# A change to a kernel

A Trainium2 kernel in Tile. Each change is traced through the code before it is run; then its result is given, and at the end why.

## The kernel

This version passes the check below. Parts that the changes do not touch are left out, as marked.

~~~python
from contextlib import ExitStack
import concourse.bass as bass
import concourse.tile as tile
from concourse import mybir
from concourse._compat import with_exitstack
F32 = mybir.dt.float32
BF = mybir.dt.bfloat16
I32 = mybir.dt.int32
AF = mybir.ActivationFunctionType
ALU = mybir.AluOpType
AX = mybir.AxisListType
PSUM = bass.MemoryType.PSUM
DRAM = bass.MemoryType.DRAM
HEADS = 8
# ... lines 15 to 20 left out
def general_path(ctx: ExitStack, tc: tile.TileContext, x, src, dst, edge_attr,
                              edge_weight, Wq, bq, Wk, bk, Wv, bv, Wo, bo, lam, out):
    nc = tc.nc
    N, F = x.shape
    E = src.shape[0]
    P = 128
    NH = -(-N // P)
    NREST = N - (NH - 1) * P
    NPART, NFIN = 14, 7
# ... lines 30 to 32 left out
    B = 4
# ... lines 34 to 52 left out
    nc.vector.tensor_scalar(ident_hi, ident, float(P), None, op0=ALU.mult)
# ... lines 54 to 57 left out
    slots = consts.tile([P, P], BF, name="slots")
    nc.gpsimd.iota(slots, pattern=[[1, P]], base=0, channel_multiplier=0,
                   allow_small_or_imprecise_dtypes=True)
# ... lines 61 to 69 left out
    def node_rows(t, lo, hi):
        return t[lo * P:hi * P, :].rearrange("(h p) f -> p h f", p=P)
    nc.vector.memset(x_sb[:, NH - 1, :], 0.0)
    for lo in range(0, NH, NPART):
        hi = min(lo + NPART, NH - 1)
        nc.sync.dma_start(x_sb[:, lo:hi, :], node_rows(x, lo, hi))
# ... lines 76 to 87 left out
    with tc.tile_pool(name="wload", bufs=2) as wload, \
            tc.tile_pool(name="wps", bufs=2, space=PSUM) as wps:
        for w, to in ((Wq, wqv[:, 0, :]), (Wv, wqv[:, 1, :]), (Wk, wk), (Wo, wo)):
            w_in = wload.tile([P, F], F32, name="w_in")
            nc.sync.dma_start(w_in, w)
            w_ps = wps.tile([P, F], F32, name="w_ps")
            nc.tensor.transpose(w_ps, w_in, ident)
            nc.scalar.copy(to, w_ps)
# ... lines 96 to 105 left out
    with tc.tile_pool(name="prep", bufs=1) as prep:
# ... lines 107 to 135 left out
    with tc.tile_pool(name="node", bufs=2) as node, \
            tc.tile_pool(name="node_ps", bufs=2, space=PSUM) as node_ps, \
            tc.tile_pool(name="hist", bufs=4) as hist, \
            tc.tile_pool(name="hist_ps", bufs=1, space=PSUM) as hist_ps:
        for lo in range(0, NH, NPART):
# ... lines 141 to 149 left out
            for i in range(NPART):
# ... lines 151 to 153 left out
                h_ps = node_ps.tile([P, P], F32, name="h_ps")
                nc.tensor.transpose(h_ps, h, ident)
                hT = node.tile([P, P], F32, name="hT", bufs=3)
                nc.scalar.activation(hT, h_ps, AF.Relu)
                qv_ps = node_ps.tile([P, 2, F], F32, name="qv_ps")
                nc.tensor.matmul(qv_ps, ones, bqv, start=True, stop=False)
                nc.tensor.matmul(qv_ps, hT, wqv, start=False, stop=True)
                nc.scalar.copy(q_sb[:, i, :], qv_ps[:, 0, :])
                nc.scalar.copy(v_sb[:, lo + i, :], qv_ps[:, 1, :])
# ... lines 163 to 176 left out
        before = hist.tile([P, 1], F32, name="before", bufs=1)
        nc.vector.tensor_copy(before, before_ps)
        nc.vector.tensor_scalar(end, upto, before, None, op0=ALU.add)
        nc.vector.tensor_sub(start, end, degree)
    def to_rows(pool, at, shape, name):
        p = shape[0]
        a = pool.tile([P] + shape[1:], I32, name=name + "_a")
        b = pool.tile([P] + shape[1:], I32, name=name + "_b")
        c = pool.tile([P] + shape[1:], I32, name=name + "_c")
        nc.vector.tensor_scalar(a[:p], at, P - 1, 4, op0=ALU.bitwise_and, op1=ALU.logical_shift_left)
        nc.vector.tensor_scalar(b[:p], at, 7, C - 1, op0=ALU.logical_shift_right, op1=ALU.bitwise_and)
        nc.vector.tensor_scalar(c[:p], at, 11, 11, op0=ALU.logical_shift_right,
                                op1=ALU.logical_shift_left)
        nc.vector.tensor_tensor(a[:p], a[:p], b[:p], op=ALU.bitwise_or)
        nc.vector.tensor_tensor(a[:p], a[:p], c[:p], op=ALU.bitwise_or)
        return a
    with tc.tile_pool(name="work", bufs=3) as work, \
            tc.tile_pool(name="tables", bufs=3) as tables, \
            tc.tile_pool(name="edge_ps", bufs=1, space=PSUM) as edge_ps:
        whole = edge_attr[:J * P, :].rearrange("(p j) f -> p j f", p=P)
        table = start
        for j, nb, p in groups:
            ea = work.tile([P, B, F], F32, name="ea", bufs=4)
# ... lines 200 to 203 left out
            qq = work.tile([P, B, 2, F], F32, name="qq", bufs=4)
# ... lines 205 to 209 left out
            oh_lo, oh_hi = one_hots(work, j, nb, p)
# ... lines 211 to 221 left out
            loT = work.tile([P, B, P], F32, name="loT", bufs=2)
            nc.scalar.copy(loT[:, :nb, :p], loT_ps[:, :nb, :p])
            first_ps = edge_ps.tile([P, B, NH], F32, name="first_ps")
            nexts = tables.tile([P, B, NH], F32, name="nexts")
            at = work.tile([P, 2, B], F32, name="at")
            for b in range(nb):
# ... lines 228 to 230 left out
                same = work.tile([P, P], F32, name="same", bufs=2)
# ... lines 232 to 235 left out
            for b in range(nb):
                own = work.tile([P, NH], F32, name="own", bufs=2)
# ... lines 238 to 240 left out
            place = work.tile([P, B], I32, name="place")
            nc.vector.tensor_add(place[:p, :nb], at[:p, 0, :nb], at[:p, 1, :nb])
            row = to_rows(work, place[:p, :nb], [p, nb], "row")
# ... lines 244 to 246 left out
            eT = work.tile([P, B, P], F32, name="eT", bufs=2)
            nc.scalar.copy(eT[:, :nb, :p], eT_ps[:, :nb, :p])
            k_ps = edge_ps.tile([P, B, F], F32, name="k_ps", bufs=2)
            nc.tensor.matmul(k_ps[:p, :nb, :], ones[:, :p], bk_row[:, :nb, :], start=True, stop=False)
            for b in range(nb):
                nc.tensor.matmul(k_ps[:p, b, :], eT[:, b, :p], wk, start=False, stop=(b == nb - 1))
            prod = work.tile([P, B, 3, F], F32, name="prod", bufs=2)
            nc.vector.tensor_mul(prod[:p, :nb, 0:2, :], qq[:p, :nb, :, :],
                                 k_ps[:p, :nb, None, :].to_broadcast([p, nb, 2, F]))
            nc.vector.tensor_mul(prod[:p, :nb, 2, :], qq[:p, :nb, 0, :], qq[:p, :nb, 1, :])
            line = work.tile([P, B, R], F32, name="line")
# ... lines 258 to 260 left out
            nc.scalar.copy(line[:p, :nb, ATT], att[:p, j:j + nb])
            nc.scalar.copy(line[:p, :nb, DST:],
# ... lines 263 to 270 left out
    W = 512
    NB = W // P
    lists = ordered.rearrange("(g s e c) r -> s e g (c r)", g=4, s=NS, e=P)
    kept = states.rearrange("(g s e c) r -> s e g c r", g=4, s=NS, e=P)
    with tc.tile_pool(name="scan", bufs=2) as scan, \
            tc.tile_pool(name="scan_ps", bufs=2, space=PSUM) as scan_ps, \
            tc.tile_pool(name="back_ps", bufs=2, space=PSUM) as back_ps:
        last_d, last_m, last_den, last_num = None, None, None, None
        for s in range(NS):
            ls = scan.tile([P, 4, C, R], F32, name="ls", bufs=3)
            nc.sync.dma_start(ls.rearrange("p g c r -> p g (c r)"), lists[s])
            for c0 in range(0, C, NB):
# ... lines 283 to 302 left out
                else:
                    nc.scalar.copy(d[:, 0:1], last_d)
                    nc.scalar.copy(m[:, 0:1], last_m)
                nc.scalar.copy(d[:, 1:], d_ps)
# ... lines 307 to 330 left out
                for i, t in enumerate((m[:, 1:], den, num)):
# ... lines 332 to 335 left out
                    nc.scalar.copy(ts[:, :, :, i, :].rearrange("p g b r -> p b g r"), t_ps)
                nc.sync.dma_start(kept[s, :, :, c0:c0 + NB, :].rearrange("e g c r -> e g (c r)"),
                                  ts.rearrange("p g b i r -> p g (b i r)"))
    with tc.tile_pool(name="ends", bufs=1) as ends, \
            tc.tile_pool(name="fin", bufs=2) as fin, \
            tc.tile_pool(name="fin_ps", bufs=2, space=PSUM) as fin_ps:
# ... lines 342 to 344 left out
        some = ends.tile([P, NH], F32, name="some")
        nc.vector.tensor_scalar(some, degree, 0.0, None, op0=ALU.is_gt)
# ... lines 347 to 355 left out
        rows = to_rows(ends, spot, [P, 4, NH], "rows")
        for lo in range(0, NH, NFIN):
            st = fin.tile([P, NFIN, 4, 3 * R], F32, name="st", bufs=3)
            for i in range(NFIN):
                for g in range(4):
                    nc.gpsimd.indirect_dma_start(
                        out=st[:, i, g, :], out_offset=None, in_=states,
                        in_offset=bass.IndirectOffsetOnAxis(ap=rows[:, g, lo + i:lo + i + 1], axis=0))
# ... lines 364 to 399 left out
            for i in range(0, NFIN, B):
# ... lines 401 to 404 left out
                hT = fin.tile([P, B, P], F32, name="hT")
                nc.scalar.copy(hT[:, :nb], h_ps[:, :nb])
                o_ps = fin_ps.tile([P, B, F], F32, name="o_ps")
                nc.tensor.matmul(o_ps[:, :nb, :], ones, bo_row[:, :nb, :], start=True, stop=False)
                for b in range(nb):
                    nc.tensor.matmul(o_ps[:, b, :], hT[:, b, :], wo, start=False, stop=(b == nb - 1))
                o = fin.tile([P, B, F], F32, name="o")
                nc.scalar.copy(o[:, :nb], o_ps[:, :nb])
# ... lines 413 to 415 left out
            hi = min(lo + NFIN, NH - 1)
            nc.sync.dma_start(node_rows(out, lo, hi), y[:, :hi - lo, :])
# ... lines 418 to 420 left out
def ordered_path(ctx: ExitStack, tc: tile.TileContext, flag, x, src, dst, edge_attr, edge_weight,
                 Wq, bq, Wk, bk, Wv, bv, Wo, bo, lam, out):
    nc = tc.nc
    N, F = x.shape
    E = src.shape[0]
    P = 128
    NI = -(-N // P)
    NP = P * NI
    BE, JN = 512, 4
    NB = -(-E // BE)
    S = 5
    T = (NB + S - 1) // S
    G = T - 1
    RB = 4
    RW = NB // RB
    RC = RB * BE
    EL = E - (NB - 1) * BE
    assert S * G + 1 == NB and NB % RB == 0 and EL % JN == 0
    W = 42
    K3 = 3 * W
    H3 = 3 * HEADS
    R = S * H3
    HEAD = 64
    NU, CU = NI // 2, 7
# ... lines 445 to 454 left out
        of = parts_of(u)
        t = -(-(UN * (u + 1) + NEAR - START * of[0]) // RATE)
        return t + 2 if len(of) == 1 and t < T else None
    def first_use(g):
        lo, hi = g * JN * P, (g + 1) * JN * P
        return min((t for t in range(G) for s in range(S)
                    if START * s + RATE * t - NEAR < hi and START * s + RATE * t + NEAR + W > lo),
# ... lines 462 to 475 left out
    FB = HEAD + BE
    far_d = dram.tile([(NB + 1) * FB], BF, name="far_d")
    sums = [dram.tile([NP, 2, 2 * H3], F32, name=f"sums{i}") for i in range(S)]
    pinned = {}
    def pin(inst):
        engine = str(inst.ins.engine)
        if engine in pinned:
            tc.add_manual_dep(inst.ins, pinned[engine], mybir.DependencyInfo(
                mybir.DependencyClass.NoSync, mybir.DependencyReason.DATA), reason="in order")
        pinned[engine] = inst.ins.name
        return inst
    consts = ctx.enter_context(tc.tile_pool(name="consts", bufs=1))
    jp = consts.tile([P, P], I32, name="jp")
    pin(nc.gpsimd.iota(jp, pattern=[[1, P]], base=0, channel_multiplier=-1))
    ident = consts.tile([P, P], F32, name="ident")
    pin(nc.vector.tensor_scalar(ident, jp, 0.0, None, op0=ALU.is_equal))
# ... lines 492 to 500 left out
    pin(nc.gpsimd.iota(threes, pattern=[[3, W]], base=0, channel_multiplier=-1,
                   allow_small_or_imprecise_dtypes=True))
    nc.vector.tensor_scalar(threes, threes, 0.0, None, op0=ALU.is_le)
    nc.vector.tensor_reduce(third, threes, AX.X, ALU.add)
    before = consts.tile([P, 1], F32, name="before")
# ... lines 506 to 519 left out
    blank = jp.bitcast(F32)[:, :2 * 2 * H3]
# ... lines 521 to 528 left out
    for to in ends_t:
# ... lines 530 to 536 left out
    ends_ab = consts.tile([P, REST * JN, 2, 2 * H3], F32, name="ends_ab")
# ... lines 538 to 543 left out
    gath = edges.enter_context(tc.tile_pool(name="gath", bufs=QQ))
    load = edges.enter_context(tc.tile_pool(name="load", bufs=2))
    sources = {}
    def load_sources(t, of=slice(0, S)):
# ... lines 548 to 559 left out
        lo = t if t < G else t - 1
        return lo, slice(0, S * G) if t < G else slice(1, S * G + 1)
    def fetch(t):
        if t >= T:
            return
        at, part = block_rows(t)
# ... lines 566 to 570 left out
        if t % 2 == 0:
# ... lines 572 to 574 left out
            of = bass.AP(far_d.tensor, far_d.offset + lo, [[G * FB, S], [0, H3], [1, n * FB]])
            pin(nc.sync.dma_start(fars[t // 2][:, :n].rearrange("r b f -> r (b f)"), of))
        far = fars[t // 2][:, t % 2]
        to = [mybir.EngineType.SP] if t < G - 1 else [mybir.EngineType.SP, mybir.EngineType.Activation]
# ... lines 579 to 585 left out
    def fetch_rows(t, of=range(S)):
# ... lines 587 to 610 left out
    def gather(g, held=None):
        if g < end:
            qq = qqs[g] = firsts[g] if g < FIRST else gath.tile([P, JN, F], F32, name="qq")
            for j in range(JN):
                rows = pin(nc.gpsimd.indirect_dma_start(
# ... lines 616 to 619 left out
                if held is not None:
                    tc.add_manual_dep(rows.ins, held, mybir.DependencyInfo(
# ... lines 622 to 633 left out
        at = s * G * BE
# ... lines 635 to 645 left out
    def gather_few():
        rows = gath.tile([P, JN, F], F32, name="qq")[:2 * EL]
        few["q"], few["ea"] = rows[:EL, 0:2, :], rows[:EL, 2, :]
        pin(nc.sync.dma_start(few["ea"], edge_attr[end * BE:, :]))
        pin(nc.gpsimd.indirect_dma_start(
            out=rows[:, 0, :], out_offset=None, in_=q_table,
            in_offset=bass.IndirectOffsetOnAxis(ap=few["i"], axis=0)))
        return rows
    def part_few(rows):
        pin(nc.sync.dma_start(rows[:EL, 1, :], rows[EL:, 0, :]))
# ... lines 656 to 658 left out
        to = to.rearrange("p (u k) f -> p u (k f)", k=2)
# ... lines 660 to 677 left out
        pin(nc.scalar.activation(of, sq, AF.Sqrt, bias=eps, scale=1.0 / F))
# ... lines 679 to 682 left out
    with tc.tile_pool(name="prep", bufs=1) as prep, \
            tc.tile_pool(name="node", bufs=2) as node, \
            tc.tile_pool(name="prep_ps", bufs=2, space=PSUM) as prep_ps, \
            tc.tile_pool(name="node_ps", bufs=3, space=PSUM) as node_ps:
# ... lines 687 to 702 left out
        def load_x(of):
            for g, n in of:
                n = len(range(g * JN, min(NI, (g + n) * JN)))
                nodes_in(xq[:, g * JN:g * JN + n, :], g * 2, n // 2, nc.sync)
        load_x(runs[:1])
        load_sources(0, slice(1, S))
        pin(nc.sync.dma_start(w_in[:, 0, :], Wq))
        load_x(runs[1:2])
        load_x(runs[2:8])
        load_sources(1)
        load_x(runs[8:])
# ... lines 714 to 736 left out
        def turn_edges(of, to, which=range(RB)):
# ... lines 738 to 747 left out
            return prep.tile([P, RC], BF, name="of", tag="of")[:RW]
        due = places.bitcast(F32)
        pin(nc.gpsimd.iota(due, pattern=[[RATE, T], [START, S]], base=0, channel_multiplier=0,
                           allow_small_or_imprecise_dtypes=True))
        def near_due():
            offset = prep.tile([1, T, S], F32, name="offset", tag="terms")
# ... lines 754 to 759 left out
        def cast_dst():
            pin(nc.scalar.copy(dst_f, dst_r))
# ... lines 762 to 782 left out
        def store_far():
            rows = far_d[:NB * FB].rearrange("(r a e) -> r a e", a=RB, e=FB)
            pin(nc.sync.dma_start(rows[:, :, HEAD:], got["cuts"].rearrange("r (a e) -> r a e", a=RB)))
            pin(nc.sync.dma_start(rows[:, :, :HEAD], got["heads"]))
# ... lines 787 to 789 left out
        def turn_w(i, to):
            w_ps = prep_ps.tile([P, F], F32, name="t_ps")
            pin(nc.tensor.transpose(w_ps, w_in[:, i, :], ident))
            pin(nc.scalar.copy(to, w_ps))
# ... lines 794 to 812 left out
        def turn_h(p):
            n = len(tiles_of(p))
            h_ps = node_ps.tile([P, JN, P], F32, name="h_ps")
            for b, i in enumerate(tiles_of(p)):
                pin(nc.tensor.transpose(h_ps[:, b, :], xq[:, i, :], ident))
            hT = hTs[p] = node.tile([P, JN, P], F32, name="hT", bufs=2)
            pin(nc.scalar.copy(hT[:, :n], h_ps[:, :n]))
        def nodes_q(p):
            n, g = len(tiles_of(p)), order[p]
            q_ps = node_ps.tile([P, JN, F], F32, name="q_ps")
# ... lines 823 to 833 left out
        def term_1(i):
            q3s[i] = node.tile([P, JN, 3, F], BF, name="q3", bufs=2)
            pin(nc.scalar.copy(q3s[i][:, :, 0, :], q_of(i)))
        def term_2(i):
            rest = rests[i] = prep_ps.tile([P, JN, F], F32, name="t_ps")
            pin(nc.tensor.matmul(rest, ident, q_of(i), start=True, stop=False))
            pin(nc.tensor.matmul(rest, minus_b, q3s[i][:, :, 0, :], start=False, stop=True))
            pin(nc.scalar.copy(q3s[i][:, :, 1, :], rest))
# ... lines 842 to 848 left out
        raw["hT"], raw["q"] = {}, {}
        def raw_measure(lo, hi, g):
# ... lines 851 to 854 left out
            if g == hi - 1:
                n = (hi - lo) * JN
                of, by = [raw[k][:, lo:hi, :].rearrange("p g j -> p (g j)") for k in ("inv", "shift")]
# ... lines 858 to 862 left out
        def raw_turn(g):
            h_ps = node_ps.tile([P, JN, P], F32, name="h_ps")
            for j in range(JN):
                pin(nc.tensor.transpose(h_ps[:, j, :], qqs[g][:, j, :], ident))
            hT = raw["hT"][g] = node.tile([P, JN, P], F32, name="hT", bufs=2)
            pin(nc.scalar.copy(hT, h_ps))
        def raw_product(g):
            q_ps = raw["q"][g] = node_ps.tile([P, JN, F], F32, name="q_ps")
            for j in range(JN):
                pin(nc.tensor.matmul(q_ps[:, j, :], raw["hT"][g][:, j, :], wq, start=(j == 0),
# ... lines 873 to 881 left out
        def beside(turn, *of):
            side.setdefault(turn, []).append(of)
# ... lines 884 to 892 left out
        for lo, turn in ((0, 7), (4, 11), (8, 15), (12, 20)):
            for g in range(lo, lo + 4):
                beside(turn + g - lo, raw_measure, lo, lo + 4, g)
            beside(turn + 4, raw_root)
            beside(turn + 5, raw_invert)
# ... lines 898 to 902 left out
        def aside(turn):
            for of in side.pop(turn, []):
# ... lines 905 to 910 left out
        def measure(n):
            for at in range(done[0], min(done[0] + n, NI)):
                lo, hi = parts[0]
                if at == lo:
                    now["tiles"] = node.tile([P, 20, 6], F32, name="stats", bufs=1)
                pin(nc.vector.bn_stats(now["tiles"][:, at - lo, :], row_of(at)))
                if at == hi - 1:
                    measured.append(sum_up(node, now["tiles"][:, :hi - lo], hi - lo, inv[:, lo:hi], shift[:, lo:hi]))
# ... lines 919 to 928 left out
        for g in range(-2, GN):
# ... lines 930 to 940 left out
            for of in range(RAW):
                turn = (5 * of - 30) // 4
                if max(turn, -2) == g:
# ... lines 944 to 950 left out
        for turn in range(GN, GN + 2):
            aside(turn)
        assert not side
    fin = ctx.enter_context(tc.tile_pool(name="fin", bufs=2))
    def unit_in(to, u):
        to = to.rearrange("p k f -> p (k f)")
# ... lines 957 to 964 left out
    def scores_of(ab, score):
        den, num = ab[:, :, 0, 0:H3], ab[:, :, 0, H3:]
        pin(nc.vector.tensor_scalar(den, den, 1e-30, None, op0=ALU.max))
        pin(nc.vector.reciprocal(den, den))
        pin(nc.vector.tensor_mul(num, num, den))
        pin(nc.vector.tensor_reduce(score, num.rearrange("p n (i h) -> p n h i", i=3), AX.X, ALU.add))
    class Nodes:
        def __init__(self, of):
            self.of = of
            self.n = 2 * len(of)
            self.h = self.hT = None
        def load_x(self, to=None):
            self.x = fin.tile([P, JN, F], F32, name="x_in", bufs=5) if to is None else to
            for i, u in enumerate(self.of):
                unit_in(self.x[:, 2 * i:2 * i + 2, :], u)
        def load_sums(self, to=None, more=None):
            self.ab = fin.tile([P, JN, 2, 2 * H3], F32, name="ab", bufs=3) if to is None else to
            for i, u in enumerate(self.of):
                both = slice(2 * i, 2 * i + 2)
                pin(nc.sync.dma_start(self.ab[:, both].rearrange("p k i c -> p k (i c)"),
                                      sums[parts_of(u)[0]][u * UN:(u + 1) * UN].rearrange(
                                          "(p k) i c -> p k (i c)", p=P)))
        def load_last(self, to, q, which):
            of = [u for u in self.of if len(parts_of(u)) > which]
            if of:
                s, i = parts_of(of[0])[which], self.of.index(of[0])
                assert all(parts_of(u)[which] == s for u in of) and of == self.of[i:i + len(of)]
                pin(q.dma_start(
                    to[:, 2 * i:2 * (i + len(of))].rearrange("p (u k) i c -> p u (k i c)", k=2),
                    sums[s][of[0] * UN:(of[0] + len(of)) * UN].rearrange(
                        "(u p k) i c -> p u (k i c)", p=P, k=2)))
        def normalize(self, lo, hi):
            if lo == 0 and self.h is None:
                self.h = fin.tile([P, JN, F], F32, name="h", bufs=4)
            for b in range(lo, min(hi, self.n)):
                n = column(2 * self.of[b // 2] + b % 2)
                pin(nc.scalar.activation(self.h[:, b, :], self.x[:, b, :], AF.Relu,
                                         bias=shift[:, n:n + 1], scale=inv[:, n:n + 1]))
        def scores(self):
            n = self.n
# ... lines 1005 to 1016 stand in the diff
            if bias is not None:
                self.begin_product(to, bias)
            for b in range(self.n):
                pin(nc.tensor.matmul(to[:, b, :], self.hT[:, b, :], w, start=False,
                                     stop=(b == self.n - 1)))
        def project_v(self, to):
            self.held = to
            self.product(to, bv3, wv)
        def keep_v(self, to):
            self.product(to, bv3, wv)
            self.held = self.h[:, :self.n]
            pin(nc.scalar.copy(self.held, to[:, :self.n]))
        def weigh(self, to):
            pin(nc.vector.tensor_mul(
                self.h[:, :self.n, :].rearrange("p n (h d) -> p (n h) d", d=DIM),
                to[:, :self.n, :].rearrange("p n (h d) -> p (n h) d", d=DIM),
                self.score[:, :self.n, :].rearrange("p n h -> p (n h)")[:, :, None]
                .to_broadcast([P, self.n * HEADS, DIM])))
        def project_o(self, to, begun=False):
            n = self.n
            self.product(to, None if begun else bo3, wo)
            o = self.h[:, :n]
            self.held = to
            pin(nc.scalar.activation(o, to[:, :n], AF.Copy, scale=SLOPE))
        def add_x(self, engine):
            n, to = self.n, self.held
            o, y = self.h[:, :n], self.x[:, :n]
            large = to[:, :n] if engine is nc.vector else o
            pin(nc.vector.tensor_max(large, o, to[:, :n]))
            pin(engine.tensor_add(y, large, y))
        def store(self, q=nc.sync):
            for i, u in enumerate(self.of):
                y = self.x[:, 2 * i:2 * i + 2, :].rearrange("p k f -> p (k f)")
                if u < NU - 1:
                    pin(q.dma_start(units(out, u, 1, F)[:, 0, :], y))
                else:
                    pin(q.dma_start(out[u * UN:, :].rearrange("(p k) f -> p (k f)", k=2),
                                    y[:LAST, :]))
    pairs, todo = {}, sorted((stored_at(u), u) for u in range(NU) if stored_at(u) is not None)
    for t in range(0, T - 1, 2):
        if len(todo) > 1 and todo[1][0] <= t:
            pairs[t] = Nodes([todo.pop(0)[1], todo.pop(0)[1]])
    rest, left = [], sorted([u for _, u in todo] + [u for u in range(NU) if stored_at(u) is None])
    while left:
        n = 2 if len(left) > 1 and left[1] == left[0] + 1 else 1
        rest.append(Nodes(left[:n]))
        left = left[n:]
    rest.sort(key=lambda of: -of.n)
    with tc.tile_pool(name="work", bufs=2) as work, \
            tc.tile_pool(name="scan", bufs=2) as scan, \
            tc.tile_pool(name="ps", bufs=1, space=PSUM) as ps:
        ks, eTs, qds, q_ps, lTs = {}, {}, {}, {}, {}
        def turn(g):
            eT_ps = ps.tile([P, JN, P], F32, name="eT_ps", bufs=1)
            for j in range(JN):
                pin(nc.tensor.transpose(eT_ps[:, j, :], eas[g][:, j * F:(j + 1) * F], ident))
            eT = work.tile([P, JN, P], F32, name="eT", bufs=3)
            pin(nc.scalar.copy(eT, eT_ps))
            eTs[g] = eT
        def project(g):
            k_ps = ks[g] = ps.tile([P, JN, F], F32, name="k_ps", bufs=2)
            for j in range(JN):
                pin(nc.tensor.matmul(k_ps[:, j, :], eTs[g][:, j, :], wk, start=(j == 0), stop=False))
            pin(nc.tensor.matmul(k_ps, ones3, bk3, start=False, stop=True))
            del eTs[g]
        def spread_q(g):
            s, d = g % S, st[g // S]
            qd_ps = q_ps[g] = ps.tile([P, JN, F], F32, name="qd_ps", bufs=2)
            for j in range(JN):
                pin(nc.tensor.matmul(qd_ps[:, j, :], ohs[g][:, j * P:(j + 1) * P],
                                     d["win"][:, s, :], start=(j == 0), stop=(j == JN - 1)))
            qds[g] = work.tile([P, JN, F], F32, name="qd")
            pin(nc.scalar.copy(qds[g], qd_ps))
            del ohs[g]
        def logits(g):
            s, t = g % S, g // S
            if s == 0:
                lTs[t] = scan.tile([P, JN, S, H3], F32, name="lT", bufs=4)
            prod = work.tile([P, JN, 3, F], F32, name="prod", bufs=1)
# ... lines 1096 to 1103 left out
        assert len(rest) <= REST
# ... lines 1105 to 1112 left out
        def small(shape, name):
            return ps.tile(shape, F32, name=name, tag="small", bufs=3)
        l_end = scan.tile([R, HEAD], F32, name="l_end", bufs=1)
        nc.vector.memset(l_end, 0.0)
        def turn_logits(t):
            l_ps = small([R, P, JN], "l_ps")
# ... lines 1119 to 1122 left out
        def turn_head(t):
            n = HEAD // JN
            h_ps = small([R, n, JN], "h_ps")
# ... lines 1126 to 1129 left out
            if t == 0:
                l_few = scan.tile([R, HEAD], F32, name="l_few", bufs=1)
                pin(nc.scalar.copy(l_few, st[t]["l_head"]))
                pin(nc.sync.dma_start(l_end[:R - H3, :], l_few[H3:, :]))
        def logits_few():
            eT_ps = small([P, EL], "few_ps")
            pin(nc.tensor.transpose(eT_ps, few["ea"], ident[:EL, :EL]))
            eT = scan.tile([P, EL], F32, name="few_eT", bufs=1)
            pin(nc.scalar.copy(eT, eT_ps))
            k_ps = small([EL, F], "few_ps")
            pin(nc.tensor.matmul(k_ps, ones3[:, :EL], b3[:, 1, :], start=True, stop=False))
            pin(nc.tensor.matmul(k_ps, eT, wk, start=False, stop=True))
            prod = work.tile([P, JN, 3, F], F32, name="prod", bufs=1)[:EL, 0]
            for i in range(2):
                pin(nc.vector.tensor_mul(prod[:, 2 * i, :], few["q"][:, i, :], k_ps))
            pin(nc.vector.tensor_mul(prod[:, 1, :], few["q"][:, 0, :], few["q"][:, 1, :]))
            l = scan.tile([EL, H3], F32, name="few_l", bufs=1)
            pin(nc.vector.tensor_reduce(l, prod.rearrange("p i (h d) -> p (i h) d", d=DIM), AX.X,
                                        ALU.add))
            l_ps = small([H3, EL], "few_ps")
            pin(nc.tensor.transpose(l_ps, l, ident[:EL, :EL]))
            lT = scan.tile([H3, EL], F32, name="few_lT", bufs=1)
            pin(nc.scalar.copy(lT, l_ps))
            pin(nc.sync.dma_start(l_end[R - H3:, :EL], lT))
        def scan_here(t):
# ... lines 1155 to 1159 left out
            pin(nc.scalar.copy(last["u"], u[:, BE - 1:]))
# ... lines 1161 to 1189 left out
        def turn_max(t):
            d = st[t]
            if t == G:
                d["mT"] = small([HEAD, R], "m_ps")
                pin(nc.tensor.transpose(d["mT"], d["m"], ident[:R, :R]))
                return
            m_ps = d["mT"] = small([P, JN, R], "m_ps")
            for j in range(JN):
                pin(nc.tensor.transpose(m_ps[:, j, :], d["m"][:, j::JN], ident[:R, :R]))
        def powers(t):
            d = st[t]
            if t < G:
                mT = d["mT"].rearrange("p j (s c) -> p j s c", s=S)
                back = work.tile([P, JN, S, 2, H3], F32, name="back")
# ... lines 1204 to 1209 left out
            else:
                back = fin.tile([P, JN, F], F32, name="x_in", bufs=5).rearrange("p j f -> p (j f)")
                back = back[:HEAD, :S * 2 * H3].rearrange("p (s i c) -> p s i c", s=S, i=2)
# ... lines 1213 to 1215 left out
        def weigh_powers(t):
            back = st[t]["weigh"]
            if t == G:
                pin(nc.vector.tensor_mul(back[:, :, 1, :], back[:, :, 0, :],
                                         att_g[:, :, None].to_broadcast([HEAD, S, H3])))
                return
            at, part = block_rows(t)
            att = st[t].get("att", att_t[:, part, :].rearrange("p (s b) j -> p j s b", b=G)[:, :, :, at:at + 1])
            pin(nc.vector.tensor_mul(back[:, :, :, 1, :], back[:, :, :, 0, :],
                                     att.to_broadcast([P, JN, S, H3])))
        def select(t):
            at, part = block_rows(t)
            of = rel_d[part].rearrange("(s b) (j p) -> s b j p", b=G, j=JN)[:, at, :, :]
            if t == G:
                pin(nc.sync.dma_start(ends_t[3][1:, :].rearrange("s (j p) -> s j p", j=JN), of[:, :, :HP]))
            else:
                pin(nc.sync.dma_start(ends_t[t % 2 if t < G - 1 else 2][1:, :], of))
        def show_ends(t):
            sel = st[t]["sel"] = work.tile([P, JN, S, W], F32, name="sel", bufs=3)
            if t == G:
                of = sel[:HEAD, 0]
                d = small([HEAD, S, W], "d_ps")
                pin(nc.tensor.matmul(d.rearrange("p s w -> p (s w)"), ends_t[3],
                                     shows_g.rearrange("k s w -> k (s w)"), start=True, stop=True))
                pin(nc.scalar.activation(of, d, AF.Abs))
                pin(nc.scalar.activation(of, of, AF.Relu, bias=1.0, scale=-1.0))
                return
            for i in range(0, JN, 2):
                bank = small([P, JN * F], "d_ps")
                d = bank[:, :2 * S * W].rearrange("p (j s w) -> p j s w", j=2, s=S)
                pin(nc.tensor.matmul(bank[:, :2 * S * W], ends_t[t % 2 if t < G - 1 else 2],
                                     shows[:, i:i + 2].rearrange("k j s w -> k (j s w)"),
                                     start=True, stop=True))
                if i and t < G - 3:
                    at, part = block_rows(t)
                    att = bank[:, 2 * S * W:2 * S * W + JN * S].rearrange("p (j s) -> p j s", j=JN)
                    st[t]["att"] = att[:, :, :, None]
                    pin(nc.tensor.matmul(att, ident, att_t[:, part, :].rearrange("p (s b) j -> p j s b", b=G)
                                         [:, :, :, at], start=True, stop=True))
                pin(nc.scalar.activation(sel[:, i:i + 2], d, AF.Abs))
            pin(nc.scalar.activation(sel, sel, AF.Relu, bias=1.0, scale=-1.0))
        def to_rows(t, copy=nc.scalar.copy):
            d = st[t]
            n, js = (P, JN) if t < G else (HEAD, 1)
            rows = work.tile([P, S, 2 * H3], F32, name="rows", bufs=3)
            if t < G - 2:
                w_ps = small([3 * W, S, 2 * H3], "w_ps")
                for lo, hi in ((0, 3), (3, S)):
                    for j in range(JN):
                        pin(nc.tensor.matmul(w_ps[:(hi - lo) * W, lo:hi].rearrange("p s c -> p (s c)"),
                                             d["sel"][:n, j, lo:hi, :].rearrange("p s w -> p (s w)"),
                                             d["back"][j][:n, lo:hi].rearrange("p s i c -> p (s i c)"),
                                             start=(j == 0), stop=(j == JN - 1)))
                for lo, hi in ((0, 3), (3, S)):
# ... lines 1270 to 1276 stand in the diff
                                         d["back"][j][:n, s].rearrange("p i c -> p (i c)"),
                                         start=(s == 0 and j == 0), stop=(s == S - 1 and j == js - 1)))
            pin(copy(rows[:W, :S], w_ps))
            d["rows"] = [rows[:W, s, :] for s in range(S)]
        def put_rows(t, of=range(S), q=nc.sync):
            for s in of:
                first = 1 if t == 0 and s > 0 else 0
                upto = 1 if t == T - 1 and s < S - 1 else W
                pin(q.dma_start(
                    sums[s][first:NP][bass.ds(base_v[t][s], upto - first), t % 2, :],
                    st[t]["rows"][s][first:upto, :]))
            if S - 1 in of:
                del st[t], base_v[t]
        def later(f, t, *more):
            if 0 <= t < T:
                f(t, *more)
        def nodes_before(t, s):
# ... lines 1294 to 1316 stand in the diff
                new.turn(small([P, JN, P], "node_ps"))
            if new and not even and s == 4:
                new.weigh(new.held)
            if old and even and s == (1 if t < T else 2):
                old.turn(small([P, JN, P], "node_ps"))
            if old and even and s == 4:
                old.add_x(nc.vector)
            if old and not even and s == 0:
                old.store()
        starts = (0, 1, 3, 4, 6)
        assert len(rest) <= len(starts)
        late, turned = {}, {2: (0, 1), 5: (2, 3), 7: (4,)}
        def halves(n=2):
            return [gath.tile([P, JN, F], F32, name="qq") for _ in range(n)]
        def begin_rest(at):
            if at in turned:
                late.update(zip(turned[at], halves(len(turned[at]))))
            for r, (of, begin) in enumerate(zip(rest, starts)):
                if at == begin:
                    to, of.h = halves()
                    of.load_x(to)
                if at == begin + 2:
                    of.normalize(0, 4)
                if at == begin + 3:
                    of.hT = late[r]
                    of.turn(small([P, JN, P], "node_ps"))
                if at == begin + 4:
                    of.keep_v(small([P, JN, F], "node_ps"))
            if at == 6:
                for of in rest:
                    of.more = None
                    two = [i for i, u in enumerate(of.of) if len(parts_of(u)) > 1]
                    if two:
                        of.both = slice(2 * two[0], 2 * two[-1] + 2)
                        more = gath.tile([P, JN, F], F32, name="qq").rearrange("p j f -> p (j f)")
                        of.more = more[:, :of.n * 4 * H3].rearrange(
                            "p (k i c) -> p k i c", k=of.n, i=2)
                        of.load_last(of.more, nc.sync, 1)
        parts_q = {}
        def load_q(g):
            n = min(JN, NI - g * JN)
            of = parts_q[g] = work.tile([P, JN, F], F32, name="q_in", bufs=1)[:, :n]
            pin(nc.sync.dma_start(of.rearrange("p (u k) f -> p u (k f)", k=2),
                                  units(q_table, g * 2, n // 2, F)))
        def first_term(g):
            of = parts_q[g]
            n = of.shape[1]
            q3 = work.tile([P, JN, 3, F], BF, name="q3", bufs=1)[:, :n]
            pin(nc.scalar.copy(q3[:, :, 0, :], of))
            parts_q[g] = of, q3
        def other_terms(g):
            of, q3 = parts_q[g]
            n = of.shape[1]
            rest = small([P, JN, F], "rest_ps")[:, :n]
            parts_q[g] = of, q3, rest
            pin(nc.tensor.matmul(rest, ident, of, start=True, stop=False))
            pin(nc.tensor.matmul(rest, minus_b, q3[:, :, 0, :], start=False, stop=True))
            pin(nc.scalar.copy(q3[:, :, 1, :], rest))
        def third_term(g):
            of, q3, rest = parts_q[g]
            pin(nc.vector.tensor_sub(q3[:, :, 2, :], rest, q3[:, :, 1, :]))
        def put_terms(g):
            of, q3, rest = parts_q.pop(g)
# ... lines 1380 to 1414 left out
        def raw_turn(g):
            if SOON <= g < RAW:
                h_ps = small([P, JN, P], "node_ps")
                for j in range(JN):
                    pin(nc.tensor.transpose(h_ps[:, j, :], qqs[g][:, j, :], ident))
                raw_hT[g] = fin.tile([P, JN, P], F32, name="hT")
                pin(nc.scalar.copy(raw_hT[g], h_ps))
        def raw_product(g):
            if SOON <= g < RAW:
                q_ps = raw_q[g] = small([P, JN, F], "node_ps")
# ... lines 1425 to 1441 left out
        def sorted_in():
            bad_ps = small([1, P], "bad_ps")
# ... lines 1444 to 1470 left out
        turn(0)
        project(0)
        spread_q(0)
        turn(1)
        raw_rectify(SOON)
        for g in range(end):
# ... lines 1477 to 1481 left out
            if s == 1:
                load_sources(t + IDX)
            if g + 2 < end:
                turn(g + 2)
            fetch_edges(g + EDGES)
            one_hots(g + 3)
            if g + 1 < end:
                project(g + 1)
                behind[g + 1, 0] = pinned[products]
                spread_q(g + 1)
            logits(g)
            if s == 0:
                later(turn_head, t - 1)
                later(scan_here, t - 2)
                if t > 1:
                    scan_head(t - 1)
                later(select, t - 2)
            elif s == 1:
                later(scan_back, t - 2)
                if t == 3:
                    part_few(rows_few)
                elif t == 4:
                    logits_few()
            elif s == 2:
                later(turn_max, t - 2)
                later(powers, t - 2)
                fetch(t + 2)
                if t == G - 1:
                    turn_logits(t - 1)
                    scan_on(t - 1)
            elif s == 3:
                later(show_ends, t - 2)
                if t < G - 1:
                    later(weigh_powers, t - 2)
            elif t < G - 1:
                later(to_rows, t - 2)
# ... lines 1518 to 1527 stand in the diff
                later(put_rows, t - 3, [0, 1] if s == 0 else [s + 1])
            if t == G - 1:
                if s < 3:
                    select(G - 2 + s)
                if s == 2:
                    show_ends(G - 2)
                elif s == 4:
                    show_ends(G - 1)
            behind[g + 1, 2] = pinned[products]
            raw_last(g - 3)
            raw_add(g + SOON - 2)
            raw_product(g + SOON - 1)
            raw_turn(g + SOON)
            if SOON <= g + SOON + 1 < RAW:
                raw_rectify(g + SOON + 1)
            if g < end - 1:
                nodes_between(t, s)
            terms_between(t, s)
            if 0 < g <= S + 1:
                load_bounds(g - 1)
            if s == 4 and 10 <= t < 10 + JN:
                load_att(t - 10)
            if g == 7:
                show()
            elif 0 <= g - 21 < len(tests):
                tests[g - 21]()
            begin_rest(g - (end - DRAIN))
            if g < S:
                of = [u for u in range(NU) if g in parts_of(u)]
                pin(nc.scalar.dma_start(
                    sums[g][of[0] * UN:(of[0] + len(of)) * UN].rearrange(
# ... lines 1559 to 1578 stand in the diff
        last_pair.weigh(last_pair.held)
        to_rows(G - 2)
        put_rows(G - 2)
        to_rows(G)
        put_rows(G, q=nc.scalar)
        to_rows(G - 1, nc.vector.tensor_copy)
        put_rows(G - 1, range(3))
        put_rows(G - 1, range(3, S), nc.scalar)
# ... lines 1587 to 1593 stand in the diff
        leaving.store(nc.scalar)
        last_pair.add_x(nc.vector)
        last_pair.store(nc.scalar)
        places_o = [ps.tile([P, JN, F], F32, name="eT_ps", bufs=1)]
        for r in range(2):
            places_o += [ps.tile([P, JN, F], F32, name=name, bufs=2) for name in ("k_ps", "qd_ps")]
        for r, of in enumerate(rest):
            of.load_last(ends_ab[:, r * JN:r * JN + of.n], nc.sync, 0)
            of.begin_product(places_o[r], bo3)
        score = scan.tile([P, len(rest) * JN, HEADS], F32, name="end_score", bufs=1)
        def join(r, engine):
            ab, more = ends_ab[:, r * JN:r * JN + rest[r].n], rest[r].more
            halves_of(ab, engine)
            if more is not None:
                to = ab[:, rest[r].both, 0, :]
                pin(engine.tensor_add(to, to, more[:, rest[r].both, 0, :]))
        def begin_end(r):
            of = rest[r]
            if r < 2:
                join(r, nc.vector)
            of.score = score[:, r * JN:(r + 1) * JN]
            scores_of(ends_ab[:, r * JN:r * JN + of.n], of.score[:, :of.n])
            of.weigh(of.held)
            of.turn(small([P, JN, P], "node_ps"))
        def leave(r, q=nc.sync):
            rest[r].add_x(nc.gpsimd if r < 2 else nc.vector)
            rest[r].store(q)
# ... lines 1621 to 1631 stand in the diff
        rest[-1].project_o(places_o[-1], begun=True)
        leave(len(rest) - 2, nc.scalar)
        leave(len(rest) - 1)
@with_exitstack
def kernel_body(ctx: ExitStack, tc: tile.TileContext, x, src, dst, edge_attr,
                              edge_weight, Wq, bq, Wk, bk, Wv, bv, Wo, bo, lam, out):
    nc = tc.nc
    given = (x, src, dst, edge_attr, edge_weight, Wq, bq, Wk, bk, Wv, bv, Wo, bo, lam, out)
    flags = ctx.enter_context(tc.tile_pool(name="flags", bufs=1))
    flag = flags.tile([1, 1], I32, name="flag")
    ordered_path(tc, flag, *given)
    other = nc.values_load(flag[0:1, 0:1], min_val=0, max_val=1)
    with tc.If(other != 0):
        general_path(tc, *given)
_INS = ['x', 'src', 'dst', 'edge_attr_128', 'edge_weight1', 'L0_gnn_Wq', 'L0_gnn_bq', 'L0_gnn_Wk',
        'L0_gnn_bk', 'L0_gnn_Wv', 'L0_gnn_bv', 'L0_gnn_Wo', 'L0_gnn_bo', 'L0_gnn_lam']
_OUTS = [((12500, 128), 'float32')]
def kernel(**inputs):
    import numpy as _np
    import concourse.bacc as _bacc
    import concourse.tile as _tile
    from concourse import mybir as _mybir
    from concourse.bass_utils import run_bass_kernel_spmd as _run
    nc = _bacc.Bacc("TRN2", target_bir_lowering=False, num_devices=1)
    arrays, args = {}, []
    for name in _INS:
        a = _np.ascontiguousarray(inputs[name])
        arrays[f"in_{name}_dram"] = a
        args.append(nc.dram_tensor(f"in_{name}_dram", a.shape, _mybir.dt.from_np(a.dtype), kind="ExternalInput").ap())
    for i, (shape, dtype) in enumerate(_OUTS):
        dt = _mybir.dt.from_np(_np.dtype(dtype))
        args.append(nc.dram_tensor(f"out_{i}_dram", shape, dt, kind="ExternalOutput").ap())
    with _tile.TileContext(nc) as tc:
        kernel_body(tc, *args)
    r = _run(nc, [arrays], core_ids=[0])
    got = tuple(r.results[0][f"out_{i}_dram"] for i in range(len(_OUTS)))
    return got[0]
~~~

## The check

Each version is built for the chip and then run in the instruction-level simulator with its race detector on. The run must end, and the outputs must be finite and agree with the reference within bounds. A version can fail by a data race, a semaphore race, a deadlock, NaN or inf, wrong values, a read of memory that it has not written, or a refusal by the build. The simulator fills memory that was never written with NaN and refuses most reads of bytes that still belong to an earlier tile. Tile gives a tile its slot at its first write; tiles of one tag take their slots in the order in which the code first writes them, while other ready work may be reordered; a deadlock over slots is found when the kernel is built.

## Change 1, to the kernel above

~~~diff
--- before.py
+++ after.py
@@ -1005,12 +1005,12 @@
             score = self.score = fin.tile([P, JN, HEADS], F32, name="score")
             halves_of(self.ab[:, :n], nc.vector)
             scores_of(self.ab[:, :n], score[:, :n])
-        def turn(self, to):
+        def turn(self, to, copy=nc.scalar.copy):
             for b in range(self.n):
                 pin(nc.tensor.transpose(to[:, b, :], self.h[:, b, :], ident))
             if self.hT is None:
                 self.hT = fin.tile([P, JN, P], F32, name="hT")
-            pin(nc.scalar.copy(self.hT[:, :self.n], to[:, :self.n]))
+            pin(copy(self.hT[:, :self.n], to[:, :self.n]))
         def begin_product(self, to, bias):
             pin(nc.tensor.matmul(to[:, :self.n, :], ones3, bias[:, :self.n, :], start=True, stop=False))
         def product(self, to, bias, w):
@@ -1270,7 +1270,8 @@
                     pin(nc.scalar.copy(rows[:(hi - lo) * W, lo:hi], w_ps[:(hi - lo) * W, lo:hi]))
                 d["rows"] = [rows[s % 3 * W:(s % 3 + 1) * W, s, :] for s in range(S)]
                 return
-            w_ps = small([W, S, 2 * H3], "w_ps")
+            w_ps = ps.tile([P, JN, F], F32, name="qd_ps" if t == G else "k_ps", bufs=2)
+            w_ps = w_ps.rearrange("p j f -> p (j f)")[:W, :S * 2 * H3].rearrange("p (s c) -> p s c", s=S)
             for s in range(S):
                 for j in range(js):
                     pin(nc.tensor.matmul(w_ps[:, s, :], d["sel"][:n, j, s, :],
@@ -1294,23 +1295,29 @@
             new, old = pairs.get(t - t % 2), pairs.get(t - t % 2 - 2)
             if new and t % 2 == 1 and s == 4:
                 new.project_v(small([P, JN, F], "node_ps"))
-            if t == G - 1 and s == 4:
-                new.keep_v(small([P, JN, F], "node_ps"))
             if old and t % 2 == 0 and s == 4:
                 old.project_o(small([P, JN, F], "node_ps"))
         def nodes_between(t, s):
             new, old = pairs.get(t - t % 2), pairs.get(t - t % 2 - 2)
             even = t % 2 == 0
+            if t == G - 2 and s == 3:
+                pairs[G - 1].load_x()
             if new and even and s == 0:
-                new.load_x()
+                if t < G - 1:
+                    new.load_x()
+                else:
+                    new.normalize(0, 4)
             if new and even and s == 2:
-                new.normalize(0, 2 if t < G - 1 else 4)
+                if t < G - 1:
+                    new.normalize(0, 2)
+                else:
+                    new.turn(small([P, JN, P], "node_ps"))
             if new and even and s == 3:
                 new.load_sums()
                 if t < G - 1:
                     new.normalize(2, 4)
                 else:
-                    new.turn(small([P, JN, P], "node_ps"))
+                    new.keep_v(small([P, JN, F], "node_ps"))
             if new and not even and s == 0:
                 new.scores()
             if new and not even and s == 1:
@@ -1518,10 +1525,8 @@
                 later(turn_logits, t - 1)
             else:
                 turn_logits(G - 1)
-                pairs[G - 1].keep_v(small([P, JN, F], "node_ps"))
                 weigh_powers(G - 3)
                 scan_on(G - 1)
-                to_rows(G - 3)
             ahead, k = (t + 2, s - 3) if s > 2 else (t + 1, s + 2)
             fetch_rows(ahead, [k])
             if s < S - 1:
@@ -1559,20 +1564,21 @@
                         "(n p) i c -> p n (i c)", p=P),
                     blank[:, None, :].to_broadcast([P, 2 * len(of), 2 * 2 * H3])))
         leaving, last_pair = pairs[G - 3], pairs[G - 1]
+        show_ends(G)
+        to_rows(G - 3)
         put_rows(G - 3)
         scan_head(G - 1, st[G - 1]["l"][:, :HEAD])
         scan_back(G - 2)
         turn_max(G - 2)
-        show_ends(G)
         scan_on(G)
         scan_back(G - 1)
         powers(G - 2)
         scan_back(G)
         turn_max(G - 1)
         turn_max(G)
-        weigh_powers(G - 2)
         powers(G)
         powers(G - 1)
+        weigh_powers(G - 2)
         weigh_powers(G)
         weigh_powers(G - 1)
         last_pair.scores()
@@ -1587,7 +1593,7 @@
         for of in rest:
             if of.more is not None:
                 halves_of(of.more[:, of.both], nc.gpsimd)
-        last_pair.turn(small([P, JN, P], "node_ps"))
+        last_pair.turn(small([P, JN, P], "node_ps"), nc.vector.tensor_copy)
         leaving.project_o(small([P, JN, F], "node_ps"))
         last_pair.project_o(small([P, JN, F], "node_ps"))
         leaving.add_x(nc.vector)
@@ -1621,11 +1627,12 @@
         for r in range(2, len(rest)):
             join(r, nc.gpsimd)
         begin_end(0)
-        for r in range(1, len(rest) - 1):
+        rest[0].project_o(places_o[0], begun=True)
+        begin_end(1)
+        for r in range(2, len(rest) - 1):
             begin_end(r)
             rest[r - 1].project_o(places_o[r - 1], begun=True)
-            if r > 1:
-                leave(r - 2)
+            leave(r - 2)
         rest[-2].project_o(places_o[-2], begun=True)
         begin_end(len(rest) - 1)
         leave(len(rest) - 3)
~~~

### Trace

1. The diff in order.
 - `Nodes.turn` gains `copy`; the default keeps `nc.scalar.copy`. It touches `hT` and a `small` PSUM tile.
 - The tail branch of `to_rows` (t >= G-2) takes `w_ps` from tag `qd_ps` (t == G) or `k_ps` instead of `small`.
 - `nodes_before` loses a `keep_v`. In `nodes_between` the last pair's `load_x` moves to t = G-2, s = 3, `normalize(0, 4)` to s = 0, `turn` to s = 2 and `keep_v` to s = 3.
 - The s = 4 block at t = G-1 loses `keep_v` and `to_rows(G - 3)`.
 - After the loop, `show_ends(G)` and `to_rows(G - 3)` now open the tail, and `weigh_powers(G - 2)` follows `powers(G - 1)`.
 - `last_pair.turn` copies on VectorE.
 - `rest[0].project_o` precedes `begin_end(1)`.

2. Constants. `E` is not printed; the assertion `S * G + 1 == NB` holds with S = 5. `pairs[G - 1]` is indexed and the keys of `pairs` are even, so G-1 is even, G-2 odd and T-1 = G. For concreteness take G = 39: the pairs in question are 36 (`leaving`) and 38 (`last_pair`), with block numbers 36 to 39 in the tail.

3. New `w_ps` shape. [128, 4, 128] fp32 is 2048 B per partition, one bank. The view `[:W, :S * 2 * H3]` is 42 partitions × 240 fp32 = 960 B, rearranged to [42, 5, 48]. Each matmul writes [42, 48], and the copy to `rows[:W, :S]` matches it. Banks: `eT_ps` 1 + `k_ps` 2 + `qd_ps` 2 + `small` 3 = 8, unchanged. Only the first matmul has `start`. The Trainium skill says that this clears the written bits over the whole bank in the written quadrants, so pieces s = 1..4 overwrite and then accumulate over j. No other group is in that bank. The shape and the flags are sound.

4. Can `k_ps` or `qd_ps` starve? First writes of `k_ps` in the tail: `to_rows(37)`, `to_rows(38)`, then two tiles of `places_o`. Of `qd_ps`: `to_rows(39)`, then two of `places_o`. The last edge tiles are read in `logits(194)` and by the copy `nc.scalar.copy(qds[g], qd_ps)`, both issued earlier. The `w_ps` of 37 ends with a ScalarE copy and that of 38 with `nc.vector.tensor_copy`, both before `begin_product`. Neither copy waits for a later TensorE instruction, so both slots return.

5. Moved `load_x`. Pair 38 loads `x_in` at t = 37, s = 3. A pair 34, if there is one, was stored at t = 37, s = 0 by `old.store()`; 36 is live. Together with the tile in `powers(39)` there are three or four claims against `bufs=5`. At t = 38, s = 0 the `else` runs `normalize(0, 4)`, which creates `h` (since `lo == 0`) and reads `self.x`, already loaded. `h` has 4 slots, with 36 and 38 live.

6. `turn` at s = 2 reads all of `h`; `hT` has `bufs=2`, one for 36 and one for 38. `keep_v` at s = 3 reads that `hT`, then writes `h`, whose transposes come earlier. `nodes_between` runs under `g < end - 1`; at s = 3, g = 193 < 194 if end = S·G = 195, so the call is reached. The removed calls at s = 4 leave no gap: `last_pair.weigh(last_pair.held)` needs `held`, set by `keep_v`.

7. `show_ends(39)` before `to_rows(36)`. The `sel` tag has `bufs=3`. First writes at t = 38: sel(37) at s = 2, sel(36) at s = 3, sel(38) at s = 4, then sel(39). Formerly `to_rows(36)` had read sel(36) ahead of `show_ends(39)`; now all three slots are held when sel(39) is due. Is this a cycle? The first write of sel(39) is the ScalarE `AF.Abs`. It waits for a release, and the available one is sel(36), read by the matmuls of `to_rows(36)`. `pin` orders only instructions on one engine, so those TensorE matmuls follow the matmul of `show_ends(39)`, which writes `d_ps` and reads `ends_t[3]` and `shows_g`, never sel(39).

8. Can those matmuls reach their end without ScalarE passing the `Abs`? They read back(36), whose `weigh_powers(G - 3)` was issued at s = 4, and sel(36), whose `Relu` is earlier on ScalarE. They write one `small` tile. The `small` slots then: `d_ps` of 39 is held by the blocked `Abs`; the `d_ps` tiles of 38 and 36, the keep and turn tiles, and those of `begin_rest` are all read by ScalarE instructions before the `Abs`. So a second slot is free for `w_ps`. In the branch t < G-2 the `for lo, hi` loop issues every matmul first and the ScalarE copies afterwards. TensorE finishes, sel(36) is released, `Abs` proceeds, then the copies run. There is no cycle. A fixed rotation would hand sel(39) the slot of sel(37), but the former order would then also stall: sel(37) is read by `to_rows(37)`, behind `powers(37)`. A free-pool slot rule agrees with both versions.

9. Does `show_ends(39)` still find its inputs? `select(G - 2 + s)` at s = 2 is `select(39)`, writing `ends_t[3][1:, :]`, and `show()` ran at g = 7. `st[39]` must exist; `fetch(t + 2)` at t = 37 covers 39, though the line creating the entry is left out. `scan_head(38, ...)`, formerly ahead of it, is also left out.

10. `back` has `bufs=2`: back(36), back(37), then back(38) in `powers(38)`. `to_rows(36)` precedes them, so the slot is freed. `weigh_powers(37)` now follows `powers(38)` but still precedes `to_rows(37)`. The `mT` tiles 37, 38 and 39 take `small`; `powers(37)` precedes `turn_max(38)`, so at most two are held together.

11. `rows` has `bufs=3`, written 36, 37, 39, 38. `put_rows(36)` still follows `to_rows(36)`, and `st[36]` is deleted only there.

12. VectorE copy in `last_pair.turn`: fp32 PSUM to SBUF, one PSUM input, which is legal. VectorE order puts `weigh` before it and `leaving.add_x` after it; TensorE does turn, leaving, last. `small` holds the turn tile and two `project_o` tiles, three in all. The copy waits only for the transposes, so `last_pair.project_o` gets `hT`.

13. The `rest` tail, length 5: project 0, begin 1, begin 2, project 1, leave 0, begin 3, project 2, leave 1, then project 3 by `places_o[-2]`, begin 4. Each is projected once, after its own `turn`. Only project 0 and begin 1 changed places; `places_o[0]` was begun by `begin_product`.

14. No fault emerges. The riskiest new access is the first write of sel(39) with three older tiles live; it is closed by the matmul-only first loop of `to_rows(36)`, which depends on nothing after the `Abs`. What doubt remains lies with the slots and with the left-out creation of `st[39]`. A pass is expected.

Verdict before the run: it passes the check (chance of passing: 77 in 100).

### Result

The version passed the check.

## Why change 1 passed

A near version deadlocked:

~~~text
DeadlockException: Deadlock detected!
Tile sel_26485 (needed by I-26488, InstActivation from kernel.py::1240) is waiting for a slot of tag 'sel' (without tag= or offset=, a tile's tag is its name) of pool 'work' (bufs=3); all of that tag's slots are held by sel_26395, sel_26430, sel_26467.
Tile m_ps_26520 (needed by I-26521, InstMatmult from kernel.py::1194) is waiting for a slot of tag 'small' of pool 'ps' (bufs=3); all of that tag's slots are held by d_ps_26486, m_ps_26515, w_ps_26498.
[cut]
~~~

From that version to this one (the hunks that bear on the fault; 3 others are left out):

~~~diff
--- before.py
+++ after.py
@@ -1255,13 +1255,11 @@
                 pin(nc.scalar.activation(sel[:, i:i + 2], d, AF.Abs))
             pin(nc.scalar.activation(sel, sel, AF.Relu, bias=1.0, scale=-1.0))
-        def to_rows(t, copy=nc.scalar.copy, of=((0, 3), (3, S))):
+        def to_rows(t, copy=nc.scalar.copy):
             d = st[t]
             n, js = (P, JN) if t < G else (HEAD, 1)
+            rows = work.tile([P, S, 2 * H3], F32, name="rows", bufs=3)
             if t < G - 2:
-                if of[0][0] == 0:
-                    d["place"] = work.tile([P, S, 2 * H3], F32, name="rows", bufs=3), \
-                        small([3 * W, S, 2 * H3], "w_ps")
-                rows, w_ps = d["place"]
-                for lo, hi in of:
+                w_ps = small([3 * W, S, 2 * H3], "w_ps")
+                for lo, hi in ((0, 3), (3, S)):
                     for j in range(JN):
                         pin(nc.tensor.matmul(w_ps[:(hi - lo) * W, lo:hi].rearrange("p s c -> p (s c)"),
@@ -1269,9 +1267,8 @@
                                              d["back"][j][:n, lo:hi].rearrange("p s i c -> p (s i c)"),
                                              start=(j == 0), stop=(j == JN - 1)))
-                for lo, hi in of:
+                for lo, hi in ((0, 3), (3, S)):
                     pin(nc.scalar.copy(rows[:(hi - lo) * W, lo:hi], w_ps[:(hi - lo) * W, lo:hi]))
                 d["rows"] = [rows[s % 3 * W:(s % 3 + 1) * W, s, :] for s in range(S)]
                 return
-            rows = work.tile([P, S, 2 * H3], F32, name="rows", bufs=3)
             w_ps = ps.tile([P, JN, F], F32, name="qd_ps" if t == G else "k_ps", bufs=2)
             w_ps = w_ps.rearrange("p j f -> p (j f)")[:W, :S * 2 * H3].rearrange("p (s c) -> p s c", s=S)
@@ -1562,10 +1565,10 @@
                     blank[:, None, :].to_broadcast([P, 2 * len(of), 2 * 2 * H3])))
         leaving, last_pair = pairs[G - 3], pairs[G - 1]
+        show_ends(G)
+        to_rows(G - 3)
+        put_rows(G - 3)
         scan_head(G - 1, st[G - 1]["l"][:, :HEAD])
-        last_pair.keep_v(ps.tile([P, JN, F], F32, name="qd_ps", bufs=2))
-        show_ends(G)
         scan_back(G - 2)
         turn_max(G - 2)
-        to_rows(G - 3, of=((0, 3),))
         scan_on(G)
         scan_back(G - 1)
@@ -1576,6 +1579,4 @@
         powers(G)
         powers(G - 1)
-        to_rows(G - 3, of=((3, S),))
-        put_rows(G - 3)
         weigh_powers(G - 2)
         weigh_powers(G)
~~~

The weakest place is `show_ends(G)`, now ahead of `to_rows(G - 3)`. Its `AF.Abs` is the first write of a fourth `sel` tile while blocks G-2, G-3 and G-1 hold the three slots, so ScalarE stops until the readers of the G-3 tile are done.

The passing version issues both halves' matmuls of `to_rows(G - 3)` directly after `show_ends(G)`, and only then the copies. They need one `small` slot beside the blocked `d_ps` and nothing after the `Abs`. The `sel` slot returns, `Abs` runs, and `w_ps` is copied out.

The near version ran only `of=((0, 3),)` after `turn_max(G - 2)` and put `of=((3, S),)` behind `turn_max(G)` on TensorE's pinned order. The G-3 `sel` and `w_ps_26498` therefore stayed held. The message shows I-26488 waiting for `sel`, and I-26521 waiting for `small`, held by `d_ps_26486`, `m_ps_26515` and `w_ps_26498`. The second half could not pass I-26521, which closes the cycle. `m_ps_26515` is likely the G-1 tile, read only in `powers(G - 1)`; its reading lines are left out.

The rule comes from the code and the message: a slot returns only after its tile's last access, here a read, and `pin` fixes order within an engine. Tile's build stops there, so no program exists.

On a chip. No chip run of this version is shown, and a pass in the simulator leaves that open.

The trace in hindsight. The forecast was right. Steps 7 and 8 decided it: they named the three held `sel` tiles in order, the blocked `Abs`, and the matmul-only loop that releases the G-3 tile. Step 2's G = 39 and step 13's length 5 are assumed values. Step 8's count of free `small` slots does not list the `l_ps` of `turn_logits(G - 1)`, whose reader is left out; the pass settles that a slot was available. The pass also settles step 9's doubts about `st[39]` and the moved `scan_head`. Step 8's free-pool reading of slots agrees with the message, which says all the tag's slots are held.

To carry over. When a first write is moved ahead of the instructions that free its slot, check that every reader of one held tile can finish on its engine before anything that needs the blocked write, including readers split off to a later call.
